# A change to a kernel

A Trainium2 kernel in Tile for eight cores. Each change is traced through the code before it is run; then its result is given, and at the end why.

## The inputs

From the reference program:

~~~python
kernel_name = 'mk_prb_d1_jaxref_r8_406f87'
~~~

The reference program's inputs, by name, type and shape, before any split over the cores:

~~~text
L0_attn_x: bfloat16 [16, 512, 128]
L0_attn_Wq: bfloat16 [128, 128]
L0_attn_bq: bfloat16 [128]
L0_attn_Wk: bfloat16 [128, 128]
L0_attn_bk: bfloat16 [128]
L0_attn_Wv: bfloat16 [128, 128]
L0_attn_bv: bfloat16 [128]
L0_attn_Wo: bfloat16 [128, 128]
L0_attn_bo: bfloat16 [128]
L0_ffn_Wm: bfloat16 [128, 128]
L0_ffn_bm: bfloat16 [128]
L0_ffn_expert_emb: bfloat16 [16, 16]
L0_ffn_W1: bfloat16 [16, 16, 64]
L0_ffn_b1: bfloat16 [16, 64]
L0_ffn_W2: bfloat16 [16, 64, 16]
L0_ffn_b2: bfloat16 [16, 16]
L0_ffn_Wo: bfloat16 [128, 128]
L0_ffn_bo: bfloat16 [128]
~~~

## The kernel

This version passes the check below.

~~~python
import contextlib
import numpy as np
import ml_dtypes
import concourse.bass as bass
import concourse.tile as tile
from concourse import mybir
from concourse.libnrt import (
    PhysicalAddress,
    get_dma_mask_from_physical,
    logical_to_physical_core_id,
)
dt = mybir.dt
AF = mybir.ActivationFunctionType
OP = mybir.AluOpType
AX = mybir.AxisListType
ENG = mybir.EngineType
BF, F32 = dt.bfloat16, dt.float32
NB = 2
T = 512
NT = 4
NEG = -1.0e9
BOUND = 75.0
SCALE = 8.0 ** -0.5
EPS = 1e-5
def input_shard_spec():
    return {"L0_attn_x": (("core_a", "core_b", "hbm"), None, None)}
def _consts():
    p = np.arange(128)
    f = np.zeros((128, 128 + 128 + 4 + 8), np.float32)
    f[:, 0:128] = np.eye(128)
    f[:, 128:256] = (p[:, None] // 8) == (p[None, :] // 8)
    for j in range(4):
        f[:, 256 + j] = ((p // 8) % 4) == j
    for v in range(2):
        own = ((p // 16) % 2) == v
        for eh in range(2):
            hit = ((p % 16) // 8) == eh
            f[:, 260 + v * 4 + eh * 2] = own & hit
            f[:, 260 + v * 4 + eh * 2 + 1] = np.where(own & ~hit, NEG, 0.0)
    g = np.zeros((128, 552), np.float32)
    g[:, 0:128] = np.eye(128)
    g[:, 128:256] = (p[:, None] // 16) == (p[None, :] // 16)
    g[:, 256:272] = (p[:, None] % 16) == np.arange(16)[None, :]
    g[:, 288:296] = (p[:, None] // 16) == np.arange(8)[None, :]
    for gq in range(2):
        for hl in range(4):
            for o in range(16):
                g[16 * (4 * gq + hl) + o, 296 + 128 * gq + 32 * hl + o] = 1
    return f, g.astype(ml_dtypes.bfloat16)
def kernel(tc, ins, outs):
    nc = tc.nc
    V, S, G, PE, SP = nc.vector, nc.scalar, nc.gpsimd, nc.tensor, nc.sync
    I = ins
    out = outs[0]
    cf_np, cb_np = _consts()
    cf_d = nc.inline_tensor(cf_np, name="const_f")
    cb_d = nc.inline_tensor(cb_np, name="const_b")
    ml_d = [nc.dram_tensor(f"ml_scratch{b}", [2, 2, 8, 4, T], BF) for b in range(NB)]
    mg_d = [nc.dram_tensor(f"mg_scratch{b}", [2, 2, 8, 4, T], BF) for b in range(NB)]
    t_d = [nc.dram_tensor(f"t_scratch{b}", [2, 16, 4, T], BF) for b in range(NB)]
    with contextlib.ExitStack() as st:
        const = st.enter_context(tc.sbuf_pool(name="const", bufs=1))
        work = st.enter_context(tc.sbuf_pool(name="work", bufs=1))
        psum = contextlib.ExitStack()
        ps = psum.enter_context(tc.tile_pool(name="ps", bufs=1, space=bass.MemoryType.PSUM))
        def ct(shape, d, name):
            return const.tile(shape, d, name=name)
        def wt(shape, d, name, tag=None, bufs=1):
            return work.tile(shape, d, name=name, tag=tag, bufs=bufs) if tag else work.tile(shape, d, name=name)
        def big(name):
            return ps.tile([128, 1024], F32, name=name, tag="s", bufs=3)
        def bank1(shape, d, name):
            if late:
                return late[0].tile(shape, d, name=name, tag="o", bufs=2)
            return ps.tile(shape, d, name=name, tag="m", bufs=1)
        late = []
        class Bank:
            def __init__(self):
                self.first = None
            def mm(self, o, a, b, **kw):
                i = PE.matmul(o, a, b, start=self.first is None, stop=True, skip_group_check=True, **kw)
                if self.first is None:
                    self.first = i
                else:
                    tc.add_manual_dep(
                        i.ins, self.first.ins.name,
                        mybir.DependencyInfo(mybir.DependencyClass.NoSync, mybir.DependencyReason.DATA),
                        reason="bank start",
                    )
                return i
        pass
        pass
        x = [ct([128, NT, 128], BF, f"x{b}") for b in range(NB)]
        cf = ct([128, 268], F32, "cf")
        cb = ct([128, 552], BF, "cb")
        wq, wk, wv, wm, woa, wof = (ct([128, 128], BF, n) for n in ("wq", "wk", "wv", "wm", "woa", "wof"))
        bqc, bmc, bmp, bvc = (ct([128, 1], BF, n) for n in ("bqc", "bmc", "bmp", "bvc"))
        emb = ct([128, 16], BF, "emb")
        w1c = ct([128, 2, 64], BF, "w1c")
        w2c = ct([128, 8, 16], BF, "w2c")
        b1r = ct([128, 64], BF, "b1r")
        b2r = ct([128, 16], BF, "b2r")
        borow = ct([2, 128], BF, "borow")
        SP.dma_start(out=x[0][:], in_=I["L0_attn_x"][0].rearrange("(p n) c -> p n c", n=NT))
        S.dma_start(out=cf[:], in_=cf_d[:, :])
        SP.dma_start(out=x[1][:], in_=I["L0_attn_x"][1].rearrange("(p n) c -> p n c", n=NT))
        SP.dma_start(out=wk[:], in_=I["L0_attn_Wk"][:, :])
        SP.dma_start(out=wq[:], in_=I["L0_attn_Wq"][:, :])
        SP.dma_start(out=wm[:], in_=I["L0_ffn_Wm"][:, :])
        SP.dma_start(out=cb[:], in_=cb_d[:, :])
        for gq in range(2):
            SP.dma_start(
                out=bmp[64 * gq : 64 * gq + 64, :],
                in_=I["L0_ffn_bm"][64 * gq : 64 * gq + 64].rearrange("(h d) -> d h", h=4).unsqueeze(2),
            )
        SP.dma_start(out=bmc[:], in_=I["L0_ffn_bm"][:].unsqueeze(1))
        SP.dma_start(out=wv[:], in_=I["L0_attn_Wv"][:, :])
        SP.dma_start(out=emb[:], in_=I["L0_ffn_expert_emb"][:, :].unsqueeze(0).to_broadcast([8, 16, 16]))
        bq32, bm32 = ct([128, 1], F32, "bq32"), ct([128, 1], F32, "bm32")
        eps = ct([128, 1], F32, "eps")
        ones32 = ct([128, 1], F32, "ones32")
        ones2 = ct([2, 128], BF, "ones2")
        G.dma_start(out=bqc[:], in_=I["L0_attn_bq"][:].unsqueeze(1))
        G.memset(eps[:], EPS)
        G.memset(ones32[:], 1.0)
        va = ct([128, NB, 3, 4, 16, 9], BF, "va")
        ks = [ct([128, 4, 9, 64], BF, f"ks{b}") for b in range(NB)]
        def fixed(b):
            G.memset(ks[b][:, :, 1:9:3, :], 0.0)
            G.memset(va[:, b, 0, :, :, 8:9], 1.0)
            G.memset(va[64:128, b, 1, 1:4], 0.0)
            G.memset(va[0:64, b, 1, 1:4, :, 8:9], 1.0)
            G.memset(va[0:64, b, 2, 1:4], 0.0)
            G.memset(va[64:128, b, 2, 1:4, :, 8:9], 1.0)
        fixed(0)
        fixed(1)
        def small_loads():
            G.memset(ones2[:], 1.0)
            G.dma_start(out=bvc[:], in_=I["L0_attn_bv"][:].unsqueeze(1))
            G.dma_start(out=borow[0:1, :], in_=I["L0_attn_bo"][:].unsqueeze(0))
            G.dma_start(out=borow[1:2, :], in_=I["L0_ffn_bo"][:].unsqueeze(0))
            G.memset(b2p[:], 0.0)
        SP.dma_start(out=b1r[:], in_=I["L0_ffn_b1"][:, :].unsqueeze(0).to_broadcast([8, 16, 64]))
        SP.dma_start(out=b2r[:], in_=I["L0_ffn_b2"][:, :].unsqueeze(0).to_broadcast([8, 16, 16]))
        SP.dma_start(out=w1c[:], in_=I["L0_ffn_W1"].rearrange("(eh e) d i -> (e d) eh i", eh=2))
        for eh in range(2):
            SP.dma_start(
                out=w2c[64 * eh : 64 * eh + 64, :, :],
                in_=I["L0_ffn_W2"][8 * eh : 8 * eh + 8].rearrange("e i o -> i e o"),
            )
        SP.dma_start(out=woa[:], in_=I["L0_attn_Wo"][:, :])
        SP.dma_start(out=wof[:], in_=I["L0_ffn_Wo"][:, :])
        idf, hones, kmask = cf[:, 0:128], cf[:, 128:256], cf[:, 256:260]
        idb, bdm, rsel, hsel = cb[:, 0:128], cb[:, 128:256], cb[:, 256:288], cb[:, 288:296]
        xnT = [wt([128, T], BF, f"xnT{b}") for b in range(NB)]
        xnT32 = [wt([128, T], F32, f"xnT32{b}") for b in range(NB)]
        qx = [wt([128, 768], BF, f"qx{b}") for b in range(NB)]
        kc = [wt([128, T], BF, f"kc{b}") for b in range(NB)]
        km = [wt([128, 4, T], BF, f"km{b}") for b in range(NB)]
        okp = [wt([128, 1], F32, f"okp{b}") for b in range(NB)]
        xn = [wt([128, NT, 128], F32, f"xn{b}", "xn", 2) for b in range(NB)]
        mv = [wt([128, NT, 2], F32, f"mv{b}") for b in range(NB)]
        rstd = [wt([128, NT], F32, f"rstd{b}") for b in range(NB)]
        xp_, kp_, qp_, vp_ = {}, {}, {}, {}
        xt = wt([128, T], BF, "xt0", "cs", 2)
        S.preload_act_table_set("natural_log_exp_and_others")
        stt_ = [wt([128, NT, 6], F32, f"stt{b}") for b in range(NB)]
        def aggr(b):
            for n in range(NT):
                V.bn_aggr(out=mv[b][:, n, :], in_=stt_[b][:, n, :])
            S.activation(out=rstd[b][:], in_=mv[b][:, :, 1], func=AF.Ln, bias=eps[:])
            S.activation(out=rstd[b][:], in_=rstd[b][:], func=AF.Exp, scale=-0.5)
        def stats(b):
            for n in range(NT):
                V.bn_stats(out=stt_[b][:, n, :], in_=x[b][:, n, :])
            aggr(b)
        last_dve = [None]
        def norm(b):
            for n in range(NT):
                last_dve[0] = V.tensor_scalar(
                    out=xn[b][:, n, :], in0=x[b][:, n, :], scalar1=mv[b][:, n, 0:1], scalar2=rstd[b][:, n : n + 1],
                    op0=OP.subtract, op1=OP.mult,
                )
        def xpose(b):
            xp_[b] = bank1([128, T], F32, f"xp{b}")
            for n in range(NT):
                PE.transpose(xp_[b][:, 128 * n : 128 * n + 128], xn[b][:, n, :], idf)
        def xnt(b):
            V.tensor_copy(
                out=xnT[b][:].rearrange("c (p n) -> c n p", n=NT),
                in_=xp_[b][:].rearrange("c (n p) -> c n p", n=NT),
            )
        def xnt32(b, eng):
            (eng.copy if eng is S else eng.tensor_copy)(out=xnT32[b][:], in_=xp_[b][:])
        def first_qk():
            xp = [big("xp0_0"), big("xp0_1"), ps.tile([128, 128], F32, name="xp0_2", tag="o", bufs=1)]
            xp.append(bank1([128, 128], F32, "xp0_3"))
            qk = big("qk0")
            for n in range(NT):
                PE.transpose(xp[n][:, 0:128], xn[0][:, n, :], idf)
                S.copy(out=xt[:, 128 * n : 128 * n + 128], in_=xp[n][:, 0:128])
            for n in range(NT):
                c = slice(128 * n, 128 * n + 128)
                PE.matmul(qk[:, c], wk[:], xt[:, c], start=True, stop=True)
                PE.matmul(qk[:, T + 128 * n : T + 128 * n + 128], wq[:], xt[:, c], start=True, stop=True)
            kp_[0] = qk[:, 0:T].rearrange("c (n p) -> c p n", n=NT)
            qp_[0] = qk[:, T : 2 * T].rearrange("c (n m p) -> c m p n", n=NT, m=4)
            xp_[0] = xp
        def kproj(b):
            kp = bank1([128, T], F32, f"kp{b}")
            PE.matmul(kp[:], wk[:], xnT[b][:], start=True, stop=True)
            kp_[b] = kp[:].rearrange("c (p n) -> c p n", n=NT)
        def qproj(b):
            qp = bank1([128, T], F32, f"qp{b}")
            PE.matmul(qp[:], wq[:], xnT[b][:], start=True, stop=True)
            qp_[b] = qp[:].rearrange("c (m p n) -> c m p n", m=4, n=NT)
        ab = [wt([128, 2], F32, f"ab{b}") for b in range(NB)]
        def kevac(b):
            V.tensor_copy(out=kc[b][:].rearrange("c (p n) -> c p n", n=NT), in_=kp_[b])
            V.tensor_reduce(out=ab[b][:, 1:2], in_=kc[b][:], axis=AX.X, op=OP.max, apply_absolute_value=True)
        def qevac(b, eng):
            o = qx[b][:].rearrange("c (m t) -> c m t", m=4)[:, :, 0:128]
            o4 = o.rearrange("c m (p n) -> c m p n", n=NT)
            if eng is S:
                S.activation(out=o4, in_=qp_[b], func=AF.Identity, bias=bq32[:])
            else:
                V.tensor_scalar(out=o4, in0=qp_[b], scalar1=bq32[:], scalar2=None, op0=OP.add)
            V.tensor_reduce(out=ab[b][:, 0:1], in_=o, axis=AX.XY, op=OP.max, apply_absolute_value=True)
        def kguard_a(b):
            abp = wt([128, 1], F32, f"abp{b}")
            V.tensor_tensor(out=abp[:], in0=ab[b][:, 0:1], in1=ab[b][:, 1:2], op=OP.mult)
            bnd = bank1([128, 1], F32, f"bnd{b}")
            PE.matmul(bnd[:], hones, abp[:], start=True, stop=True)
            V.tensor_copy(
                out=qx[b][:].rearrange("p (m c) -> p m c", m=4)[:, 0:3, 128:192],
                in_=qx[b][:, 0:64].unsqueeze(1).to_broadcast([128, 3, 64]),
            )
            return bnd
        def kguard_b(b, bnd):
            V.tensor_scalar(out=okp[b][:], in0=bnd[:], scalar1=BOUND / SCALE, scalar2=None, op0=OP.is_le)
            kmo = wt([128, 4], F32, f"kmo{b}")
            V.tensor_scalar(out=kmo[:], in0=kmask, scalar1=okp[b][:], scalar2=None, op0=OP.mult)
            return kmo
        def kmasked(b, kmo, j, pool=False):
            i = V.tensor_scalar(
                out=km[b][:, j, :], in0=kc[b][:], scalar1=kmo[:, j : j + 1], scalar2=None, op0=OP.mult
            )
            o = ks[b][:, j].rearrange("p (c t) k -> p c t k", c=3)[:, :, 0:3:2, :]
            kv = kc[b][:, 64:448].rearrange("p (c t k) -> p c t k", c=3, t=2)
            if pool:
                G.tensor_scalar(out=o, in0=kv, scalar1=kmo[:, j : j + 1], scalar2=None, op0=OP.mult)
            else:
                V.tensor_scalar(out=o, in0=kv, scalar1=kmo[:, j : j + 1], scalar2=None, op0=OP.mult)
            return i
        def vproj(b, part, eng):
            n = 4 if part == 0 else 3
            vp = bank1([128, n * 128], F32, f"vp{b}_{part}")
            for i in range(n):
                o = 128 * i + 64 * part
                PE.matmul(vp[:, 128 * i : 128 * i + 128], xnT[b][:, o : o + 128], wv[:], start=True, stop=True)
            vv = vp[:].rearrange("p (i h d) -> p i h d", i=n, h=16)
            cp = eng.copy if eng is S else eng.tensor_copy
            if part == 0:
                cp(out=va[:, b, 0, :, :, 0:8], in_=vv)
            else:
                cp(out=va[0:64, b, 1, 1:4, :, 0:8], in_=vv[0:64])
                cp(out=va[64:128, b, 2, 1:4, :, 0:8], in_=vv[64:128])
        OT = [wt([128, T], BF, f"OT{b}") for b in range(NB)]
        on = [wt([128, NT, 16, 8], BF, f"on{b}") for b in range(NB)]
        def scores(b, j, half):
            tl = [big(f"s{b}_{j}_{half}_{i}") for i in range(2)]
            def mm(c0, lhsT, q0, n, start=True, stop=True):
                for g in range(4):
                    r = slice(32 * g, 32 * g + 32)
                    c = 512 * (g % 2) + c0
                    PE.matmul(
                        tl[g // 2][:, c : c + n], lhsT[r], qx[b][r, q0 : q0 + n], start=start, stop=stop,
                        tile_position=(32 * g, 0),
                    )
            kj = km[b][:, j]
            kv = ks[b][:, j].rearrange("p t k -> p (t k)")
            def edges(c0, c):
                mm(c0, kv[:, 192 * c : 192 * c + 128], 192 * (c + 1), 64, True, False)
                mm(c0, kv[:, 192 * c + 64 : 192 * c + 192], 192 * c + 64, 64, False, True)
            if half == 0:
                mm(64, kj[:, 128:256], 128, 192)
                edges(0, 0)
                mm(320, kj[:, 256:384], 0, 64)
                edges(256, 1)
            else:
                mm(64, kj[:, 384:512], 512, 192)
                edges(0, 2)
                mm(256, kj[:, 256:384], 384, 128)
                mm(384, kj[:, 0:128], 0, 128)
            return tl
        WID = (384, 512)
        def exps(b, j, half, tl):
            res = []
            for i in range(2):
                p = wt([128, 2, 512], BF, f"p{b}_{j}_{half}_{i}", "p", 4)
                S.activation(
                    out=p[:, :, 0 : WID[half]], in_=tl[i][:].rearrange("p (h t) -> p h t", h=2)[:, :, 0 : WID[half]], func=AF.Exp,
                    scale=SCALE,
                )
                res.append(p)
            return res
        def pv(b, j, half, ps_, o, bank):
            pairs_ = ((1, 128),) if half == 0 else ((3, 128), (2, 256), (0, 384))
            edges_ = ((0, 0), (1, 256)) if half == 0 else ((2, 0),)
            for g in range(4):
                p = ps_[g // 2][:, g % 2]
                h = 4 * g + j
                for m, c in pairs_:
                    c0 = m * 36 + g * 9
                    bank.mm(o[:, c0 : c0 + 9], p[:, c : c + 128], va[:, b, 0, m, h, :])
                for e, c in edges_:
                    c0 = 144 + g * 81 + e * 27
                    bank.mm(o[:, c0 : c0 + 27], p[:, c : c + 128], va[:, b, :, e + 1, h, :])
        def finish_group(b, j, o):
            ov = o[:, 0:144].rearrange("p (n h d) -> p n h d", n=NT, h=4)
            ev = o[:, 144:468].rearrange("p (h c d) -> p h c d", h=4, c=3)
            osb = wt([128, NT, 4, 9], F32, f"osb{b}_{j}", "osb", 2)
            V.tensor_copy(out=osb[:], in_=ov)
            ds = wt([64, 4, 9], F32, f"ds{b}_{j}", "ds", 2)
            V.tensor_reduce(
                out=ds[:], in_=ev[64:128, :, :, 0:9].rearrange("p h c d -> p h d c"), axis=AX.X, op=OP.add,
            )
            V.tensor_tensor(
                out=osb[0:64, 1:4], in0=osb[0:64, 1:4], in1=ev[0:64, :, :, 9:18].rearrange("p h c d -> p c h d"),
                op=OP.add,
            )
            V.tensor_tensor(
                out=osb[64:128, 0:3], in0=osb[64:128, 0:3],
                in1=ev[0:64, :, :, 18:27].rearrange("p h c d -> p c h d"), op=OP.add,
            )
            V.tensor_tensor(out=osb[0:64, 0], in0=osb[0:64, 0], in1=ds[:], op=OP.add)
            rs = wt([128, NT, 4], F32, f"rs{b}_{j}", "rs", 2)
            V.reciprocal(out=rs[:], in_=osb[:, :, :, 8])
            V.tensor_tensor(
                out=on[b][:].rearrange("p n (g j) d -> p n g j d", j=4)[:, :, :, j],
                in0=osb[:, :, :, 0:8], in1=rs[:].unsqueeze(3).to_broadcast([128, NT, 4, 8]), op=OP.mult,
            )
        def finish_batch(b, pool):
            otp = pool.tile([128, T], BF, name=f"otp{b}", tag="o", bufs=1 if pool is ps else 2)
            for n in range(NT):
                PE.transpose(otp[:, 128 * n : 128 * n + 128], on[b][:, n].rearrange("p h d -> p (h d)"), idb)
            V.tensor_copy(out=OT[b][:], in_=otp[:])
        bd = ct([128, 8, 16], BF, "bd")
        bd2 = bd[:].rearrange("p h e -> p (h e)")
        wmT = ct([128, 128], BF, "wmT")
        wmp = ct([128, 128], BF, "wmp")
        we = ct([128, 128], F32, "we")
        trep = wt([128, NB, 8, T], BF, "trep")
        mlr, mgr = {}, {}
        wop = ct([128, 2, 128], BF, "wop")
        mb = ct([128, 2, 2, 64], BF, "mb")
        b2p = ct([128, 2, 4, 32], BF, "b2p")
        cbs = ct([128, 128], F32, "cbs")
        xr = [wt([128, NT, 128], F32, f"xr{b}", "xn", 2) for b in range(NB)]
        ohT = [wt([128, 2, T], BF, f"ohT{b}") for b in range(NB)]
        gT = [wt([128, T], BF, f"gT{b}") for b in range(NB)]
        lp_, oh_, ml_, mg_, g_ = {}, {}, {}, {}, {}
        def wmt():
            G.tensor_tensor(
                out=bd[:], in0=bdm.rearrange("p (h e) -> p h e", h=8),
                in1=emb[:].unsqueeze(1).to_broadcast([128, 8, 16]), op=OP.mult,
            )
            wtp = big("wtp")[:].bitcast(BF)[:, 0:128]
            PE.transpose(wtp, wm[:], idb)
            V.tensor_copy(out=wmT[:], in_=wtp)
        def wmperm():
            V.tensor_copy(
                out=wmp[:].rearrange("c (g d h) -> c g d h", g=2, d=16),
                in_=wm[:].rearrange("c (g h d) -> c g d h", g=2, h=4),
            )
            V.tensor_copy(out=bm32[:], in_=bmp[:])
        def wemb():
            wep = bank1([128, 128], F32, "wep")
            PE.matmul(wep[:], wmT[:], bd2, start=True, stop=True)
            S.copy(out=we[:], in_=wep[:])
        def tproj(b, xin, eng, tp):
            PE.matmul(tp[:], wmp[:], xin, start=True, stop=True)
            tT = wt([128, T], BF, f"tT{b}")
            if eng is S:
                S.activation(out=tT[:], in_=tp[:], func=AF.Identity, bias=bm32[:])
            else:
                V.tensor_scalar(out=tT[:], in0=tp[:], scalar1=bm32[:], scalar2=None, op0=OP.add)
            SP.dma_start(out=t_d[b].ap().rearrange("g d h t -> (g d h) t"), in_=tT[:])
            for gq in range(2):
                SP.dma_start(
                    out=trep[:, b, 4 * gq : 4 * gq + 4].rearrange("p h t -> p (h t)"),
                    in_=t_d[b][gq].rearrange("d h t -> d (h t)").unsqueeze(0).to_broadcast([8, 16, 4 * T]),
                )
        NH = NT * 8
        def logits_mm(b, lp, ns=range(NT)):
            for n in ns:
                PE.matmul(lp[:, n], bmc[:].to_broadcast([128, 128]), bd2, start=True, stop=False)
                PE.matmul(lp[:, n], xnT32[b][:, 128 * n : 128 * n + 128], we[:], start=False, stop=True)
        def logits_evac(b, lp):
            L = wt([128, NH, 16], F32, f"L{b}", "L", 1)
            V.tensor_copy(out=L[:].rearrange("p a e -> p (a e)"), in_=lp.rearrange("p n c -> p (n c)"))
            lp_[b] = L[:]
        def logits(b):
            lp = bank1([128, NT, 128], F32, f"lp{b}")
            logits_mm(b, lp)
            lp_[b] = lp[:].rearrange("p n (h e) -> p (n h) e", e=16)
        def bc(t):
            return t[:].unsqueeze(2).to_broadcast([128, NH, 16])
        def top(b):
            L = lp_[b]
            m1, m2 = (wt([128, NH], F32, f"{n}{b}") for n in ("m1", "m2"))
            oh1, oh2 = (wt([128, NH, 16], BF, f"{n}{b}") for n in ("oh1", "oh2"))
            L2 = wt([128, NH, 16], F32, f"L2{b}", "L2", 1)
            V.tensor_reduce(out=m1[:], in_=L, axis=AX.X, op=OP.max)
            V.tensor_tensor(out=oh1[:], in0=L, in1=bc(m1), op=OP.is_equal)
            V.scalar_tensor_tensor(
                out=L2[:].rearrange("p a e -> p (a e)"), in0=oh1[:].rearrange("p a e -> p (a e)"), scalar=-1e30,
                in1=L.rearrange("p a e -> p (a e)"), op0=OP.mult, op1=OP.add,
            )
            V.tensor_reduce(out=m2[:], in_=L2[:], axis=AX.X, op=OP.max)
            V.tensor_tensor(out=oh2[:], in0=L2[:], in1=bc(m2), op=OP.is_equal)
            D = wt([128, NH, 16], F32, f"D{b}", "D", 1)
            G.tensor_tensor(out=D[:], in0=L2[:], in1=bc(m1), op=OP.subtract)
            S.activation(out=D[:], in_=D[:], func=AF.Exp)
            g2 = wt([128, NH], F32, f"g2{b}")
            V.tensor_tensor(out=g2[:], in0=m2[:], in1=m1[:], op=OP.subtract)
            S.activation(out=g2[:], in_=g2[:], func=AF.Exp)
            oh_[b] = (oh1, oh2)
            ml = wt([128, NT, 2, 64], BF, f"ml{b}", "ml", 1)
            for k, oh in enumerate((oh1, oh2)):
                ohv = oh[:].rearrange("p (n g h) e -> p n g e h", n=NT, g=2)
                mlv = ml[:].rearrange("p n k (g e h) -> p n k g e h", g=2, e=8)
                for gq in range(2):
                    V.tensor_tensor(
                        out=mlv[:, :, k, gq], in0=ohv[:, :, gq, 0:8], in1=ohv[:, :, gq, 8:16], op=OP.add
                    )
            ml_[b] = ml
            return D, g2
        def replicate(b, dst, d, src, name, bufs):
            SP.dma_start(out=d[b].ap().rearrange("k g e h t -> (k g e h) t"), in_=src)
            for k in range(2):
                for gq in range(2):
                    t = dst[b, gq, k] = wt([128, 4, T], BF, f"{name}{b}_{gq}_{k}", name, bufs)
                    SP.dma_start(
                        out=t[:].rearrange("p h t -> p (h t)"),
                        in_=d[b][k, gq].rearrange("e h t -> e (h t)").unsqueeze(1).to_broadcast([8, 16, 4 * T]),
                    )
        def flip(tp, src, i):
            for n in range(NT):
                PE.transpose(tp[:, i, 128 * n : 128 * n + 128], src(n), idb)
        def ml_flip(b):
            mlT = wt([128, T], BF, f"mlT{b}")
            tp = bank1([128, 1, T], BF, f"mlp{b}")
            flip(tp, lambda n: ml_[b][:, n].rearrange("p k c -> p (k c)"), 0)
            V.tensor_copy(out=mlT[:], in_=tp[:, 0])
            replicate(b, mlr, ml_d, mlT[:], "mlr", 5)
        def gates(b, D, g2):
            ssum, g1 = (wt([128, NH], F32, f"{n}{b}") for n in ("ssum", "g1"))
            V.tensor_reduce(out=ssum[:], in_=D[:], axis=AX.X, op=OP.add)
            V.tensor_scalar(out=ssum[:], in0=ssum[:], scalar1=1.0, scalar2=None, op0=OP.add)
            V.reciprocal(out=g1[:], in_=ssum[:])
            V.tensor_tensor(out=g2[:], in0=g2[:], in1=g1[:], op=OP.mult)
            mg = wt([128, NT, 2, 64], BF, f"mg{b}", "mg", 1)
            gsum = wt([128, NH, 16], BF, f"gsum{b}", "gsum", 1)
            gt2 = wt([128, NH, 16], BF, f"gt2{b}", "gt2", 1)
            for k, g in enumerate((g1, g2)):
                gv = g[:].rearrange("p (n g h) -> p n g h", n=NT, g=2)
                for gq in range(2):
                    sl = slice(32 * gq, 32 * gq + 32)
                    G.tensor_tensor(
                        out=mg[:, :, k, sl].rearrange("p n (e h) -> p n e h", e=8),
                        in0=ml_[b][:, :, k, sl].rearrange("p n (e h) -> p n e h", e=8),
                        in1=gv[:, :, gq].unsqueeze(2).to_broadcast([128, NT, 8, 4]), op=OP.mult,
                    )
            G.tensor_tensor(out=gsum[:], in0=oh_[b][0][:], in1=bc(g1), op=OP.mult)
            G.tensor_tensor(out=gt2[:], in0=oh_[b][1][:], in1=bc(g2), op=OP.mult)
            G.tensor_tensor(out=gsum[:], in0=gsum[:], in1=gt2[:], op=OP.add)
            mg_[b], g_[b] = mg, gsum
        def mg_flip(b):
            mgT = wt([128, T], BF, f"mgT{b}")
            tp = bank1([128, 1, T], BF, f"mgp{b}")
            flip(tp, lambda n: mg_[b][:, n].rearrange("p k c -> p (k c)"), 0)
            V.tensor_copy(out=mgT[:], in_=tp[:, 0])
            replicate(b, mgr, mg_d, mgT[:], "mgr", 8)
        def oh_flip(b):
            tp = bank1([128, 2, T], BF, f"ohp{b}")
            for k in range(2):
                flip(tp, lambda n: oh_[b][k][:, 8 * n : 8 * n + 8].rearrange("p h e -> p (h e)"), k)
            V.tensor_copy(out=ohT[b][:], in_=tp[:])
        def g_flip(b):
            tp = bank1([128, 1, T], BF, f"gp{b}")
            flip(tp, lambda n: g_[b][:, 8 * n : 8 * n + 8].rearrange("p h e -> p (h e)"), 0)
            V.tensor_copy(out=gT[b][:], in_=tp[:, 0])
        def expert_weights():
            for v in range(2):
                for eh in range(2):
                    c0 = 260 + v * 4 + eh * 2
                    V.tensor_scalar(
                        out=mb[:, v, eh, :], in0=b1r[:], scalar1=cf[:, c0 : c0 + 1], scalar2=cf[:, c0 + 1 : c0 + 2],
                        op0=OP.mult, op1=OP.add,
                    )
            for gq in range(2):
                G.tensor_tensor(
                    out=b2p[:, gq, :, 0:16], in0=b2r[:].unsqueeze(1).to_broadcast([128, 4, 16]),
                    in1=hsel[:, 4 * gq : 4 * gq + 4].unsqueeze(2).to_broadcast([128, 4, 16]), op=OP.mult,
                )
            wp = bank1([128, 2, 128], F32, "wp")
            for gq in range(2):
                PE.matmul(wp[:, gq], cb[:, 296 + 128 * gq : 424 + 128 * gq], wof[:], start=True, stop=True)
            V.tensor_copy(out=wop[:], in_=wp[:])
        def residual():
            cbp = bank1([128, 128], F32, "cbp")
            PE.matmul(cbp[:], bvc[:].to_broadcast([128, 128]), woa[:], start=True, stop=False)
            PE.matmul(cbp[:], ones2[:], borow[:], start=False, stop=True)
            V.tensor_copy(out=cbs[:], in_=cbp[:])
            for b in range(NB):
                G.tensor_tensor(
                    out=xr[b][:], in0=x[b][:], in1=cbs[:].unsqueeze(1).to_broadcast([128, NT, 128]), op=OP.add,
                )
        with tc.manual_schedule(engines={ENG.PE, ENG.Activation, ENG.DVE}):
            stats(0)
            V.tensor_copy(out=bq32[:], in_=bqc[:])
            norm(0)
            first_qk()
            for n in range(NT):
                V.bn_stats(out=stt_[1][:, n, :], in_=x[1][:, n, :])
            kevac(0)
            aggr(1)
            qevac(0, S)
            for n in range(NT):
                S.copy(out=xnT32[0][:, 128 * n : 128 * n + 128], in_=xp_[0][n][:, 0:128])
            wmt()
            wmperm()
            wep = bank1([128, 128], F32, "wep")
            PE.matmul(wep[:], wmT[:], bd2, start=True, stop=True)
            S.copy(out=we[:], in_=wep[:])
            tproj(0, xt[:], S, ps.tile([128, T], F32, name="tp0", tag="o", bufs=1))
            bnd = kguard_a(0)
            V.tensor_copy(
                out=xnT[0][:].rearrange("c (p n) -> c n p", n=NT), in_=xt[:].rearrange("c (n p) -> c n p", n=NT)
            )
            kmo = kguard_b(0, bnd)
            kmasked(0, kmo, 0)
            vproj(0, 0, S)
            cur0 = scores(0, 0, 0)
            vproj(0, 1, V)
            for j in range(1, 4):
                kmasked(0, kmo, j)
            norm(1)
        def attend(b, cur):
            for j in range(4):
                p0 = exps(b, j, 0, cur)
                cur = scores(b, j, 1)
                o = ps.tile([128, 468], F32, name=f"o{b}_{j}", tag="o", bufs=1)
                bank = Bank()
                pv(b, j, 0, p0, o, bank)
                p1 = exps(b, j, 1, cur)
                if j < 3:
                    cur = scores(b, j + 1, 0)
                pv(b, j, 1, p1, o, bank)
                finish_group(b, j, o)
        xpose(1)
        xnt(1)
        xnt32(1, V)
        kproj(1)
        kevac(1)
        qproj(1)
        qevac(1, V)
        kmo = kguard_b(1, kguard_a(1))
        for j in range(4):
            kmasked(1, kmo, j)
        attend(0, cur0)
        vproj(1, 0, S)
        vproj(1, 1, S)
        lp0 = bank1([128, NT, 128], F32, "lp0")
        logits_mm(0, lp0)
        logits_evac(0, lp0[:])
        gate0 = top(0)
        tproj(1, xnT[1][:].rearrange("c (p n) -> c n p", n=NT), V, bank1([128, T], F32, "tp1"))
        ml_flip(0)
        gates(0, *gate0)
        mg_flip(0)
        logits(1)
        gate1 = top(1)
        ml_flip(1)
        gates(1, *gate1)
        mg_flip(1)
        oh_flip(0)
        g_flip(0)
        attend(1, scores(1, 0, 0))
        small_loads()
        with tc.issue_after(last_dve[0].ins):
            expert_weights()
        okn = bank1([1, 1], F32, "okn")
        for b in range(NB):
            PE.matmul(okn[:], okp[b][:], ones32[:], start=b == 0, stop=b == NB - 1)
        flag = ct([1, 1], dt.int32, "flag")
        V.tensor_scalar(out=flag[:], in0=okn[:], scalar1=NB * 128 - 0.5, scalar2=None, op0=OP.is_ge)
        def safe_attention(b):
            for j in range(4):
                V.tensor_scalar(
                    out=km[b][:, j, :], in0=kc[b][:], scalar1=kmask[:, j : j + 1], scalar2=None, op0=OP.mult
                )
            for m in range(4):
                mk = wt([128, T], F32, f"mk{b}_{m}", "xn", 2)
                V.memset(mk[:], -1e30)
                V.memset(mk[0:64, max(128 * m - 64, 0) : 128 * m + 128 if m else T], 0.0)
                V.memset(mk[64:128, 128 * m : min(128 * m + 192, T)], 0.0)
                for h in range(16):
                    g = h // 4
                    r = slice(32 * g, 32 * g + 32)
                    sp = big(f"fs{b}_{m}_{h}")
                    PE.matmul(
                        sp[:, 0:T], qx[b][r, 192 * m : 192 * m + 128], km[b][r, h % 4, :], start=True, stop=True,
                        tile_position=(32 * g, 0),
                    )
                    sm = wt([128, T], F32, f"fm{b}_{m}_{h}", "L2", 1)
                    mx = wt([128, 1], F32, f"fx{b}_{m}_{h}", "fx", 2)
                    V.tensor_tensor(out=sm[:], in0=sp[:, 0:T], in1=mk[:], op=OP.add)
                    V.tensor_reduce(out=mx[:], in_=sm[:], axis=AX.X, op=OP.max)
                    V.tensor_scalar(out=mx[:], in0=mx[:], scalar1=-SCALE, scalar2=None, op0=OP.mult)
                    pm = wt([128, T], BF, f"fp{b}_{m}_{h}", "hid", 5)
                    S.activation(out=pm[:], in_=sm[:], func=AF.Exp, scale=SCALE, bias=mx[:])
                    pt = bank1([128, T], BF, f"ft{b}_{m}_{h}")
                    for i in range(4):
                        PE.transpose(pt[:, 128 * i : 128 * i + 128], pm[:, 128 * i : 128 * i + 128], idb)
                    ptb = wt([128, T], BF, f"fb{b}_{m}_{h}", "hid", 5)
                    V.tensor_copy(out=ptb[:], in_=pt[:])
                    fo = ps.tile([128, 9], F32, name=f"fo{b}_{m}_{h}", tag="o", bufs=1)
                    for i in range(4):
                        PE.matmul(
                            fo[:], ptb[:, 128 * i : 128 * i + 128], va[:, b, 0, i, h, :], start=i == 0, stop=i == 3
                        )
                    rs = wt([128, 1], F32, f"fr{b}_{m}_{h}", "fr", 2)
                    V.reciprocal(out=rs[:], in_=fo[:, 8:9])
                    V.tensor_scalar(
                        out=on[b][:, m, h, :], in0=fo[:, 0:8], scalar1=rs[:], scalar2=None, op0=OP.mult
                    )
        engines = (ENG.PE, ENG.Activation, ENG.DVE)
        safe = {e: nc.values_load(flag[0:1, 0:1], engines=(e,), min_val=0, max_val=1) for e in engines}
        tc.switch_hint(safe, n=2, label="guard")
        for arm in tc.Switch(safe, n=2, hint="guard"):
            if arm == 0:
                for b in range(NB):
                    safe_attention(b)
        units = [(b, th, k) for b in range(NB) for th in range(2) for k in range(2)]
        NU = len(units)
        Z = {}
        def make_z(i):
            b, th, k = units[i]
            z = Z[i] = wt([128, 8, 256], BF, f"z{i}", "z", 4)
            ts = slice(256 * th, 256 * th + 256)
            for gq in range(2):
                (V if i in (1, 5) else G).tensor_tensor(
                    out=z[:, 4 * gq : 4 * gq + 4], in0=mlr[b, gq, k][:, :, ts],
                    in1=trep[:, b, 4 * gq : 4 * gq + 4, ts], op=OP.mult,
                )
        every = ct([128, 8, NB, T], BF, "every")
        ot = [ct([128, NT, 128], BF, f"ot{b}") for b in range(NB)]
        comb_, HID, GE, PRE = {}, {}, {}, {}
        def mask_mm(i):
            b, th, k = units[i]
            ts = slice(256 * th, 256 * th + 256)
            banks = [Bank() for _ in range(4)]
            pre = PRE[i] = [pf.tile([128, 512], F32, name=f"pre{i}_{g}", tag="pre", bufs=4) for g in range(4)]
            for v in range(2):
                for g in range(4):
                    banks[g].mm(
                        pre[g][:, 256 * v : 256 * v + 256],
                        mb[32 * g : 32 * g + 32, v].rearrange("p e i -> p (e i)"),
                        ohT[b][32 * g : 32 * g + 32, k, ts], tile_position=(32 * g, 0),
                    )
            return banks
        def w1_mm(i, g, banks):
            banks[g].mm(
                PRE[i][g][:], w1c[:].rearrange("p e i -> p (e i)"),
                Z[i][:, 2 * g : 2 * g + 2].rearrange("p h t -> p (h t)"),
            )
            h = HID[i, g] = wt([128, 512], BF, f"hid{i}_{g}", "hid", 5)
            S.activation(out=h[:], in_=PRE[i][g][:], func=AF.Gelu)
        def w2_mm(i, g):
            b, th, k = units[i]
            e = pf.tile([128, 512], F32, name=f"eo{i}_{g}", tag="eo", bufs=2)[:]
            PE.matmul(e, w2c[:].rearrange("p e o -> p (e o)"), HID[i, g][:], start=True, stop=True)
            t = GE[i, g] = wt([128, 2, 256], BF, f"ge{i}_{g}", "ge", 8)
            V.tensor_tensor(
                out=t[:], in0=e.rearrange("p (h t) -> p h t", h=2),
                in1=mgr[b, g // 2, k][:, 2 * (g % 2) : 2 * (g % 2) + 2, 256 * th : 256 * th + 256], op=OP.mult,
            )
        def comb_mm(i):
            b, th, k = units[i]
            if k == 0:
                comb_[b, th] = (pf.tile([128, 2, 256], F32, name=f"comb{b}_{th}", tag="o", bufs=2), Bank())
            comb, bank = comb_[b, th]
            if k == 0:
                for gq in range(2):
                    bank.mm(
                        comb[:, gq], b2p[:, gq].rearrange("p h o -> p (h o)"), gT[b][:, 256 * th : 256 * th + 256],
                    )
            for gq in range(2):
                for hl in range(4):
                    bank.mm(
                        comb[32 * hl : 32 * hl + 32, gq], rsel, GE[i, 2 * gq + hl // 2][:, hl % 2],
                        tile_position=(0, 32 * hl),
                    )
        def out_chunk(b, th):
            comb, _ = comb_[b, th]
            cs = wt([128, T], BF, f"cs{b}_{th}", "cs", 2)[:].rearrange("p (q t) -> p q t", q=2)
            S.copy(out=cs, in_=comb[:])
            fin = pf.tile([128, 2, 128], F32, name=f"fin{b}_{th}", tag="o", bufs=2)
            otv = OT[b][:].rearrange("c (p n) -> c n p", n=NT)
            for n in range(2):
                PE.matmul(fin[:, n], otv[:, 2 * th + n], woa[:], start=True, stop=False)
                for gq in range(2):
                    PE.matmul(
                        fin[:, n], cs[:, gq, 128 * n : 128 * n + 128], wop[:, gq], start=False, stop=gq == 1,
                    )
            sl = slice(2 * th, 2 * th + 2)
            V.tensor_tensor(out=ot[b][:, sl], in0=fin[:], in1=xr[b][:, sl], op=OP.add)
        psum.close()
        pf = st.enter_context(tc.tile_pool(name="pf", bufs=1, space=bass.MemoryType.PSUM))
        late.append(pf)
        st.enter_context(tc.manual_schedule(engines={ENG.PE, ENG.Activation, ENG.DVE}))
        sends = [(0, 0, 4), (1, 0, 2), (1, 2, 4)]
        with tc.collective(replica_groups=[list(range(8))], shared_outs=[every[:]], sems=len(sends)) as cc:
            def send(si):
                b, n0, n1 = sends[si]
                cols = slice(128 * n0, 128 * n1)
                ov = out[:, :, :].rearrange("(r b) (p n) c -> p b r (n c)", b=NB, n=NT)
                src = ot[b][:].rearrange("p n c -> p (n c)")[:, cols]
                for arm in tc.SwitchCoreId([ENG.Pool, ENG.SP], n=128):
                    r = arm.logical % 8
                    node = arm.logical - r
                    def phys(q):
                        return logical_to_physical_core_id(node + q, arm.node_id_4, trn_type="TRN2")
                    dst = phys(0)
                    if r:
                        pa = PhysicalAddress.from_phys(dst, node_id=arm.node_id_4)
                        cc.remote_dma(
                            every[:, r, b, cols], src, remote_sem=cc.sems[si],
                            pid=pa.pnc, routing_id=pa.rid, dma_engine_mask=get_dma_mask_from_physical(phys(r), dst),
                        )
                    else:
                        SP.dma_start(out=ov[:, b, 0, cols], in_=src)
                        if si == 0:
                            cc.wait_entry_barrier(synchronizes=[every[:]])
                        inc = sum(bin(get_dma_mask_from_physical(phys(q), dst)).count("1") for q in range(1, 8))
                        cc.wait_inc(cc.sems[si], inc, acquire=[every[:, :, b, cols]])
                        SP.dma_start(out=ov[:, b, 1:8, cols], in_=every[:, 1:8, b, cols])
            for i in range(4):
                make_z(i)
            banks = mask_mm(0)
            for g in range(4):
                w1_mm(0, g, banks)
            for i in range(NU):
                if i + 1 < NU:
                    banks = mask_mm(i + 1)
                for g in range(4):
                    if i + 1 < NU:
                        w1_mm(i + 1, g, banks)
                    w2_mm(i, g)
                if i + 4 < NU:
                    make_z(i + 4)
                if i == 0:
                    finish_batch(0, pf)
                    finish_batch(1, pf)
                    residual()
                elif i == 1:
                    oh_flip(1)
                    g_flip(1)
                if i:
                    comb_mm(i - 1)
                    b, th, k = units[i - 1]
                    if k:
                        out_chunk(b, th)
                        if (b, th) == (0, 1):
                            send(0)
                        elif b:
                            send(1)
            comb_mm(NU - 1)
            out_chunk(1, 1)
            send(2)
~~~

## The check

Each version is built for the chip and then run in the instruction-level simulator with its race detector on. The run must end, and the outputs must be finite and agree with the reference within bounds. A version can fail by a data race, a semaphore race, a deadlock, NaN or inf, wrong values, a read of memory that it has not written, or a refusal by the build. The simulator fills memory that was never written with NaN and refuses most reads of bytes that still belong to an earlier tile. Tile gives a tile its slot at its first write; tiles of one tag take their slots in the order in which the code first writes them, while other ready work may be reordered; a deadlock over slots is found when the kernel is built. The race detector takes semaphore waits and drains, with what follows from them, as order. Queue order serves between TensorE's matmuls and transposes, except in the row-tile case below; on another engine it does not order a compute instruction's write after an earlier compute instruction's read, whatever the distance. It also counts as data races, when nothing orders them, two engines on one PSUM bank and 32-partition quadrant, reads included; two matmuls from different row tiles of one tiling mode into one bank and quadrant; and two Pool instructions in which different Q7 cores both read or both write the same 16 partitions, the cores being counted from each operand's start partition. A wait on an engine's compute instruction covers its earlier compute instructions. Most reads of SBUF or PSUM bytes last written under another tensor's name are refused, padding included.

## Change 1, to the kernel above

~~~diff
--- before.py
+++ after.py
@@ -569,7 +569,15 @@
         kmo = kguard_b(1, kguard_a(1))
         for j in range(4):
             kmasked(1, kmo, j)
+        okn = bank1([1, 1], F32, "okn")
+        for b in range(NB):
+            PE.matmul(okn[:], okp[b][:], ones32[:], start=b == 0, stop=b == NB - 1)
+        flag = ct([1, 1], dt.int32, "flag")
+        V.tensor_scalar(out=flag[:], in0=okn[:], scalar1=NB * 128 - 0.5, scalar2=None, op0=OP.is_ge)
         attend(0, cur0)
+        safe = nc.values_load(
+            flag[0:1, 0:1], engines=(ENG.PE, ENG.Activation, ENG.DVE, ENG.Pool), min_val=0, max_val=1
+        )
         vproj(1, 0, S)
         vproj(1, 1, S)
         lp0 = bank1([128, NT, 128], F32, "lp0")
@@ -591,25 +599,20 @@
         small_loads()
         with tc.issue_after(last_dve[0].ins):
             expert_weights()
-        okn = bank1([1, 1], F32, "okn")
-        for b in range(NB):
-            PE.matmul(okn[:], okp[b][:], ones32[:], start=b == 0, stop=b == NB - 1)
-        flag = ct([1, 1], dt.int32, "flag")
-        V.tensor_scalar(out=flag[:], in0=okn[:], scalar1=NB * 128 - 0.5, scalar2=None, op0=OP.is_ge)
         def safe_attention(b):
             for j in range(4):
                 V.tensor_scalar(
                     out=km[b][:, j, :], in0=kc[b][:], scalar1=kmask[:, j : j + 1], scalar2=None, op0=OP.mult
                 )
             for m in range(4):
-                mk = wt([128, T], F32, f"mk{b}_{m}", "xn", 2)
+                mk = wt([128, T], F32, f"mk{b}_{m}", "L", 1)
                 V.memset(mk[:], -1e30)
                 V.memset(mk[0:64, max(128 * m - 64, 0) : 128 * m + 128 if m else T], 0.0)
                 V.memset(mk[64:128, 128 * m : min(128 * m + 192, T)], 0.0)
                 for h in range(16):
                     g = h // 4
                     r = slice(32 * g, 32 * g + 32)
-                    sp = big(f"fs{b}_{m}_{h}")
+                    sp = pf.tile([128, T], F32, name=f"fs{b}_{m}_{h}", tag="pre", bufs=4)
                     PE.matmul(
                         sp[:, 0:T], qx[b][r, 192 * m : 192 * m + 128], km[b][r, h % 4, :], start=True, stop=True,
                         tile_position=(32 * g, 0),
@@ -621,12 +624,12 @@
                     V.tensor_scalar(out=mx[:], in0=mx[:], scalar1=-SCALE, scalar2=None, op0=OP.mult)
                     pm = wt([128, T], BF, f"fp{b}_{m}_{h}", "hid", 5)
                     S.activation(out=pm[:], in_=sm[:], func=AF.Exp, scale=SCALE, bias=mx[:])
-                    pt = bank1([128, T], BF, f"ft{b}_{m}_{h}")
+                    pt = pf.tile([128, T], BF, name=f"ft{b}_{m}_{h}", tag="pre", bufs=4)
                     for i in range(4):
                         PE.transpose(pt[:, 128 * i : 128 * i + 128], pm[:, 128 * i : 128 * i + 128], idb)
                     ptb = wt([128, T], BF, f"fb{b}_{m}_{h}", "hid", 5)
                     V.tensor_copy(out=ptb[:], in_=pt[:])
-                    fo = ps.tile([128, 9], F32, name=f"fo{b}_{m}_{h}", tag="o", bufs=1)
+                    fo = pf.tile([128, 9], F32, name=f"fo{b}_{m}_{h}", tag="o", bufs=2)
                     for i in range(4):
                         PE.matmul(
                             fo[:], ptb[:, 128 * i : 128 * i + 128], va[:, b, 0, i, h, :], start=i == 0, stop=i == 3
@@ -636,19 +639,13 @@
                     V.tensor_scalar(
                         out=on[b][:, m, h, :], in0=fo[:, 0:8], scalar1=rs[:], scalar2=None, op0=OP.mult
                     )
-        engines = (ENG.PE, ENG.Activation, ENG.DVE)
-        safe = {e: nc.values_load(flag[0:1, 0:1], engines=(e,), min_val=0, max_val=1) for e in engines}
-        tc.switch_hint(safe, n=2, label="guard")
-        for arm in tc.Switch(safe, n=2, hint="guard"):
-            if arm == 0:
-                for b in range(NB):
-                    safe_attention(b)
         units = [(b, th, k) for b in range(NB) for th in range(2) for k in range(2)]
         NU = len(units)
         Z = {}
+        zbuf = [wt([128, 8, 256], BF, f"z{i}") for i in range(4)]
         def make_z(i):
             b, th, k = units[i]
-            z = Z[i] = wt([128, 8, 256], BF, f"z{i}", "z", 4)
+            z = Z[i] = zbuf[i % 4]
             ts = slice(256 * th, 256 * th + 256)
             for gq in range(2):
                 (V if i in (1, 5) else G).tensor_tensor(
@@ -720,7 +717,6 @@
         psum.close()
         pf = st.enter_context(tc.tile_pool(name="pf", bufs=1, space=bass.MemoryType.PSUM))
         late.append(pf)
-        st.enter_context(tc.manual_schedule(engines={ENG.PE, ENG.Activation, ENG.DVE}))
         sends = [(0, 0, 4), (1, 0, 2), (1, 2, 4)]
         with tc.collective(replica_groups=[list(range(8))], shared_outs=[every[:]], sems=len(sends)) as cc:
             def send(si):
@@ -747,36 +743,41 @@
                         inc = sum(bin(get_dma_mask_from_physical(phys(q), dst)).count("1") for q in range(1, 8))
                         cc.wait_inc(cc.sems[si], inc, acquire=[every[:, :, b, cols]])
                         SP.dma_start(out=ov[:, b, 1:8, cols], in_=every[:, 1:8, b, cols])
+            def experts():
+                banks = mask_mm(0)
+                for g in range(4):
+                    w1_mm(0, g, banks)
+                for i in range(NU):
+                    if i + 1 < NU:
+                        banks = mask_mm(i + 1)
+                    for g in range(4):
+                        if i + 1 < NU:
+                            w1_mm(i + 1, g, banks)
+                        w2_mm(i, g)
+                    if i + 4 < NU:
+                        make_z(i + 4)
+                    if i == 0:
+                        finish_batch(0, pf)
+                        finish_batch(1, pf)
+                        residual()
+                    elif i == 1:
+                        oh_flip(1)
+                        g_flip(1)
+                    if i:
+                        comb_mm(i - 1)
+                        b, th, k = units[i - 1]
+                        if k:
+                            out_chunk(b, th)
+                comb_mm(NU - 1)
+                out_chunk(1, 1)
             for i in range(4):
                 make_z(i)
-            banks = mask_mm(0)
-            for g in range(4):
-                w1_mm(0, g, banks)
-            for i in range(NU):
-                if i + 1 < NU:
-                    banks = mask_mm(i + 1)
-                for g in range(4):
-                    if i + 1 < NU:
-                        w1_mm(i + 1, g, banks)
-                    w2_mm(i, g)
-                if i + 4 < NU:
-                    make_z(i + 4)
-                if i == 0:
-                    finish_batch(0, pf)
-                    finish_batch(1, pf)
-                    residual()
-                elif i == 1:
-                    oh_flip(1)
-                    g_flip(1)
-                if i:
-                    comb_mm(i - 1)
-                    b, th, k = units[i - 1]
-                    if k:
-                        out_chunk(b, th)
-                        if (b, th) == (0, 1):
-                            send(0)
-                        elif b:
-                            send(1)
-            comb_mm(NU - 1)
-            out_chunk(1, 1)
-            send(2)
+            with tc.manual_schedule(engines={ENG.PE, ENG.Activation, ENG.DVE}):
+                with tc.If(safe > 0, preferred_fallthrough_block=True) as guard:
+                    experts()
+                with guard.Else():
+                    for b in range(NB):
+                        safe_attention(b)
+                    experts()
+            for i in range(len(sends)):
+                send(i)
~~~

### Trace

1. The hunks, in order.
 - After `kmasked(1, ...)`: `okn` (PSUM tag "m"), its two matmuls and `flag` move ahead of `attend(0, cur0)`. One `values_load` on PE, Activation, DVE and Pool follows `attend(0)`.
 - The old `okn`/`flag` block is removed.
 - `safe_attention`: `mk` goes from tag "xn" to "L"; `sp`, `pt` go to `pf` "pre"; `fo` goes to `pf` "o".
 - The three-engine Switch is removed; `zbuf` (four fixed tiles) replaces tag "z".
 - The `manual_schedule` entered on `st` after `late.append(pf)` is removed.
 - The expert loop becomes `experts()`, traced in an If arm and, after `safe_attention`, in an Else arm. All sends come after the If.

2. Moved `okn`. Its operands are `okp[0]`, `okp[1]` and `ones32`. `okp[0]` is written by `kguard_b(0, bnd)` in the first region and `okp[1]` by `kguard_b(1, kguard_a(1))` just above. `ones32` comes from an early `G.memset`. Tag "m" has one buffer: `bnd1` is read by `okp[1]`, then `okn` takes the slot, `flag` reads it, and `vp1_0` is next. Nothing in that chain needs a later tile. `late` is still empty, so `bank1` uses `ps`. Every read has its writer.

3. Sense of the flag. It is 1 when the count of good partitions is at least 255.5, that is, all 256. The old Switch ran `safe_attention` in arm 0. The new `tc.If(safe > 0, ...)` runs plain `experts()` for 1 and `safe_attention` plus `experts()` in Else. The sense is kept.

4. Do the engines in the arms all hold the value? `experts()` issues PE, S, V, and G (`make_z` for 4, 6, 7, and the `residual` adds). `safe_attention` issues V, PE, S. No SP instruction remains: `oh_flip`, `g_flip`, `finish_batch` and `residual` contain no DMA, and the sends are outside. The load names PE, Activation, DVE and Pool, exactly this set. Pool was absent from the old Switch because its arm had no Pool work; its addition matches the larger arms.

5. `zbuf`. Size is 8·256·2 = 4096 bytes, four tiles, 16 KiB, as with the old tag of four buffers. Trips: `make_z(0..3)` fill z0..z3 before the If. At i = 0, `w1_mm(1, ...)` has been issued and `make_z(4)` overwrites z0, last read by `w1_mm(0, ...)`; Tile tracks this write after read on the one tile. At i = 3, `make_z(7)` overwrites z3, read by `w1_mm(3)` in trip 2. From i = 4 on none is made.

6. What does the Else arm see? The dictionary `Z` after the first trace holds Z[0] = z0 and Z[4] = z0. At run time only one arm executes, so in Else z0 still holds unit 0 from before the If. With a rotating tag, tile z0's slot would already have gone to z4 during the first trace; the fixed tiles remove this. The `make_z(4)` inside Else again writes the same tensor name.

7. Other state shared by both traces. `PRE`, `HID`, `GE` and `comb_` are overwritten before being read in the second trace: `comb_mm` at k = 0 makes a new tile and a new `Bank`, and `mask_mm` makes four new `Bank`s. So no manual dependency crosses from one arm to the other, and every first matmul in a bank has `start` true in its own arm. `xr`, `OT`, `ohT[1]`, `gT[1]` and `ot` are written in both arms before use. Tile names such as `pre0_0` recur; the printed lines do not show how the builder treats equal names.

8. Does `mlr` deadlock? There are five slots and eight tiles. `mlr[1,0,0]` takes the fifth; the next waits for `mlr[0,0,0]`, read by `make_z(0)` and `make_z(2)`. Both stand before the If, as does `make_z(1)` on V. No wait reaches into an arm, although `make_z(4)` inside needs `mlr[1]`: its loads precede it without a cycle.

9. `mk` and the "xn" slots. `xr` takes its slots in the first arm and is still live in Else. `mk` on "xn" would have shared that tag's two slots with `xr`. On "L" it is 512·4 = 2048 bytes, equal to `L0`, whose readers in `top(0)` are finished. `sm` on "L2" is the same size. That sharing is avoided.

10. PSUM in `pf`. "pre" 4 + "eo" 2 + "o" 2 = 8 banks, the whole of a partition's 16 KiB by the Trainium skill's PSUM page. `sp` is 2048 bytes, `pt` 1024, both within a bank. In `safe_attention` "pre" goes sp 0, pt 1, sp 2, pt 3, then sp 0 again, after V has read it. When g changes from 0 to 1 (h = 4), the row tile changes, but the reused bank was read by V before release, so a semaphore separates the two TensorE writes.

11. The "o" tag in `experts()`, manual order, begins: `otp0`, `otp1`, `cbp`, `ohp1`, `gp1`, `comb0_0`, `fin0_0`, `comb0_1`. With two slots each predecessor is evacuated before its successor's successor is written. `comb0_0` is read by `S.copy` before `fin0_0` finishes. The removed sends issued only on Pool and SP, so the arm's PE, Activation and DVE order is unchanged.

12. The sends. `ot[b]` is written in either arm, and the SP and Pool reads follow the If; Tile's dependency covers both arms. Order is 0, 1, 2 on every core; three separate `cc.sems` are kept, and `wait_entry_barrier` stays at `si == 0`. Column ranges 0:512 of batch 0, then 0:256 and 256:512 of batch 1, are disjoint.

13. Loss of the outer `manual_schedule`. Outside the If it covered only the first `make_z` calls, of which unit 1 is on V; data dependencies order those. How a `manual_schedule` accepts an If within it is not printed.

14. Weighing. The riskiest new access is the Else arm's read of z0 to z3, closed by `z = Z[i] = zbuf[i % 4]`; next the `xn` slots, closed by `mk` on "L". What remains is builder behaviour on an If with Pool inside manual scheduling, and repeated names. No fault follows from the printed lines, so a pass is forecast, with a build refusal or slot deadlock as the chief alternative.

Verdict before the run: it passes the check (chance of passing: 72 in 100).

### Result

The version passed the check.

## Why change 1 passed

A near version deadlocked:

~~~text
concourse.bass_interp.DeadlockException: Deadlock detected!
Tile z4_1420 (needed by I-1421, InstTensorTensor from kernel.py::650) is waiting for a slot of tag 'z' of pool 'work' (bufs=4); all of that tag's slots are held by z0_1341, z1_1344, z2_1347, z3_1350.
Tile comb0_0_1500 (needed by I-1501, InstMatmult from kernel.py::81) is waiting for a slot of tag 'o' of pool 'pf' (bufs=2); all of that tag's slots are held by gp1_1494, ohp1_1484.
If the tiles on a line above must be live at the same time, raise bufs= for their tag or give some of them another tag.
[cut]
~~~

From that version to this one:

~~~diff
--- before.py
+++ after.py
@@ -643,7 +643,8 @@
         NU = len(units)
         Z = {}
+        zbuf = [wt([128, 8, 256], BF, f"z{i}") for i in range(4)]
         def make_z(i):
             b, th, k = units[i]
-            z = Z[i] = wt([128, 8, 256], BF, f"z{i}", "z", 4)
+            z = Z[i] = zbuf[i % 4]
             ts = slice(256 * th, 256 * th + 256)
             for gq in range(2):
~~~

The easiest place to break was the z buffers, because `experts()` is traced twice: once under `tc.If(safe > 0, ...)` and again under `guard.Else()`. `make_z(0..3)` stand before the If, so z0 to z3 are read by the matmuls of both arms. With the near version's `wt([128, 8, 256], BF, f"z{i}", "z", 4)`, `make_z(4)` in the first arm needs a fifth tile of tag 'z'. A tile written before the If and used inside it keeps its slot until the If ends, and z0, written by `make_z(0)` before the If, is read by the `w1_mm(0, g, banks)` of both arms.

The message shows this: z4 waits while "all of that tag's slots are held by" z0, z1, z2, z3. The wait of comb0_0 for tag 'o', held by gp1 and ohp1, is likely a consequence, since tag 'o' is the same in the passing version.

`z = Z[i] = zbuf[i % 4]` asks for no new slot. `make_z(4)` rewrites z0 itself, which needs only the earlier `w1_mm(0, ...)` reads of the same arm. At run time only one arm executes, so Else still finds unit 0 in z0.

On a chip. No chip run of this version is shown, and a pass in the simulator leaves that open.

The trace in hindsight. The forecast was right. Steps 5 and 6 decided it: they take `zbuf` as fixed tiles and see that Else must still find unit 0 in z0.

Step 6 is false in "z0's slot would already have gone to z4 during the first trace": the slot could not go, since z0 still had readers in Else, and the near version stopped in the build with z0 to z3 holding the tag.

Step 8 applied "No wait reaches into an arm" to `mlr`, which the pass bears out, but did not apply the same slot reasoning to tag 'z'.

Steps 7, 13 and 14 left repeated names and an If within `manual_schedule` as unprinted builder behaviour; the pass settles both for this code.

To carry over. When a body is traced into both arms of an If, check each tag that it rotates: a tile written before the If and read in both arms keeps its slot through the first arm, so that arm cannot take the slot for a new tile.
